# A change to a kernel

A Trainium2 kernel in raw Bass. Each change is traced through the code before it is run; then its result is given, and at the end why.

## The inputs

From the reference program:

~~~python
kernel_name = 'mk_metaformer_d1_conv_nchw256_225dac'
_drawn_inputs = setup_inputs
def setup_inputs(seed: int = 0):
    np.random.seed(seed)
    _w = jnp.asarray
    def _rec_inputs():
        import jax
        import jax.numpy as jnp
        _gk = jax.random.key(seed)
        x = -0.000125 + 0.9999 * jax.random.normal(jax.random.fold_in(_gk, 1), (32, 256, 64, 64), jnp.float32)
        return x
    x = _rec_inputs()
    def _L0_conv_setup():
        import jax, jax.numpy as jnp
        import numpy as np
        K = 2
        LAMBDA_ALPHA = 1.0
        LAMBDA_BETA = 0.5
        key = jax.random.key(seed)
        k1, k2, k3, k4, k5 = jax.random.split(key, 5)
        bs, C, H, W = (32, 256, 64, 64)
        R = 8
        hid = C // R
        x = jax.random.normal(k1, (bs, C, H, W), dtype=jnp.float32)
        w1 = jax.random.normal(k2, (hid, C), dtype=jnp.float32) * 0.05
        b1 = jnp.zeros((hid,), dtype=jnp.float32)
        w2 = jax.random.normal(k3, (K, 2 * C, hid), dtype=jnp.float32) * 0.05
        b2 = jax.random.normal(k4, (K, 2 * C), dtype=jnp.float32) * 0.05
        return {'x': x, 'w1': w1, 'b1': b1, 'w2': w2, 'b2': b2}
    _L0_conv_all = _L0_conv_setup()
    _L0_conv_in = {k: v for k, v in _L0_conv_all.items() if k in ('w1', 'b1', 'w2', 'b2', )}
    del _L0_conv_all
    def _L0_ffn_setup():
        import jax, jax.numpy as jnp
        import numpy as np
        B, S, D = (8, 4096, 256)
        H = 4 * D
        CAPACITY = 0.5
        key = jax.random.key(seed)
        ks = jax.random.split(key, 6)
        x = jax.random.normal(ks[0], (B, S, D), dtype=jnp.float32)
        attention_mask = jnp.zeros((B, 1, 1, S), dtype=jnp.float32)
        wr = jax.random.normal(ks[1], (D, 1), dtype=jnp.float32) * 0.02
        br = jnp.zeros((1,), dtype=jnp.float32)
        w1 = jax.random.normal(ks[2], (D, H), dtype=jnp.float32) * 0.02
        b1 = jnp.zeros((H,), dtype=jnp.float32)
        w2 = jax.random.normal(ks[3], (H, D), dtype=jnp.float32) * 0.02
        b2 = jnp.zeros((D,), dtype=jnp.float32)
        return {'x': x, 'attention_mask': attention_mask, 'wr': wr, 'br': br, 'w1': w1, 'b1': b1, 'w2': w2, 'b2': b2}
    _L0_ffn_all = _L0_ffn_setup()
    _L0_ffn_in = {k: v for k, v in _L0_ffn_all.items() if k in ('attention_mask', 'wr', 'br', 'w1', 'b1', 'w2', 'b2', )}
    del _L0_ffn_all
    return {
        "x": x,
        "L0_conv_w1": _L0_conv_in["w1"],
        "L0_conv_b1": _L0_conv_in["b1"],
        "L0_conv_w2": _L0_conv_in["w2"],
        "L0_conv_b2": _L0_conv_in["b2"],
        "L0_ffn_attention_mask": _L0_ffn_in["attention_mask"],
        "L0_ffn_wr": _L0_ffn_in["wr"],
        "L0_ffn_br": _L0_ffn_in["br"],
        "L0_ffn_w1": _L0_ffn_in["w1"],
        "L0_ffn_b1": _L0_ffn_in["b1"],
        "L0_ffn_w2": _L0_ffn_in["w2"],
        "L0_ffn_b2": _L0_ffn_in["b2"],
    }
def setup_inputs(seed=0):
    import zlib
    import numpy as np
    out = dict(_drawn_inputs(seed))
    spreads = {'L0_conv_b1': (0.0, 0.8), 'L0_ffn_b1': (0.0, 0.8), 'L0_ffn_b2': (0.0, 0.8)}
    factors = {'L0_conv_w1': 8.0,
     'L0_conv_w2': 8.0,
     'L0_conv_b2': 4.316,
     'L0_ffn_wr': 5.84,
     'L0_ffn_w1': 6.815,
     'L0_ffn_w2': 6.354}
    for name, (base, spread) in spreads.items():
        noise = np.random.default_rng([zlib.crc32(name.encode()), seed]).standard_normal(out[name].shape)
        drawn = base * np.exp(spread * noise) if base else spread * noise
        out[name] = jnp.asarray(drawn.astype(out[name].dtype))
    for name, factor in factors.items():
        out[name] = (out[name] * factor).astype(out[name].dtype)
    return out
~~~

## The kernel

This version passes the check below. Parts that the changes do not touch are left out, as marked.

~~~python
from contextlib import ExitStack
from concourse import mybir
from concourse.bass import IndirectOffsetOnAxis
ALU = mybir.AluOpType
ACT = mybir.ActivationFunctionType
F32 = mybir.dt.float32
F32R = mybir.dt.float32r
BF16 = mybir.dt.bfloat16
I32 = mybir.dt.int32
U32 = mybir.dt.uint32
AX_X = mybir.AxisListType.X
P = 128
DMA = 16
LAG = 2
G_RING = 3
AUX = 2
TURN = 3
X_RING = 4
EXTRA = 4
EPS_C = 1e-6
EPS_T = 1e-5
AT = dict(LT=-84.5, LTd=2, N1=-80, N1d=2, N1M=-64.5, NORM=-63, NORMd=1.1, SUM=-54, SE=-53.5,
          CV=-50, N2=-48.5, CVd=2.5, LX=-62, N2M=-29.5, TK=-27, TKd=1.4, ZS=-27.5, ZSd=1.5, RANK=-15.8,
          SC=-13.5, SCd=1.0)
def plan(chunks, fchunks, steps):
    slots = {e: [[] for _ in range(2 * steps)] for e in ("SP", "POOL", "PE", "ACT", "DVE")}
    def put(stage, k, **at):
        for engine, step in at.items():
            periods, slot = divmod(int(round(2 * step)), 2 * steps)
            slots[engine][slot].append((stage, -periods, k))
    hb = steps // fchunks
    for f in range(fchunks):
        t = hb * f
        put("RL", f, SP=t - 4 if f == 0 else t - 5)
        put("XN", f, ACT=t - 2.5)
        put("XT", f, PE=t - 1.5, ACT=t - 1.5, DVE=t - 1)
        put("FS", f, POOL=t + hb + 2.5)
    for k in range(chunks):
        t = AT["CV"] + AT["CVd"] * k
        put("LX", k, SP=AT["LX"] + AT["CVd"] * k)
        put("CV", k, PE=t, ACT=t, DVE=t + 0.5)
    for k in range(chunks):
        t = AT["N2"] + AT["CVd"] * k
        put("N2", k, PE=t, ACT=t, DVE=t + 0.5)
    for i in range(4):
        put("N2M", i, DVE=AT["N2M"] + 0.5 * i)
    for r in range(8):
        t = AT["TK"] + AT["TKd"] * r
        put("TK", r, DVE=t, PE=t + 0.5)
    put("RANK1", 0, DVE=AT["RANK"], PE=AT["RANK"] + 0.5)
    for i in range(2):
        put("RANK2", i, DVE=AT["RANK"] + 1 + 0.5 * i)
    for k in range(chunks):
        t = AT["ZS"] + AT["ZSd"] * k
        put("ZS", k, POOL=t)
        put("DO", k, SP=t + 1)
        put("SC", k, POOL=AT["SC"] + AT["SCd"] * k)
    for k in range(chunks):
        put("LT", k, SP=AT["LT"] + AT["LTd"] * k)
        put("N1", k, DVE=AT["N1"] + AT["N1d"] * k)
    for i in range(2):
        put("N1M", i, DVE=AT["N1M"] + 0.5 * i)
    for k in range(chunks):
        t = AT["NORM"] + AT["NORMd"] * k
        put("NORM", k, ACT=t, POOL=t + 0.5)
    put("SUM", 0, PE=AT["SUM"])
    t = AT["SE"]
    put("SE1", 0, DVE=t, PE=t + 0.5, ACT=t + 0.5)
    put("SE2", 0, DVE=t + 1, PE=t + 1.5)
    put("SE3", 0, DVE=t + 2, ACT=t + 2)
    put("SE4", 0, DVE=t + 2.5)
    return slots
def bank_uses(plan_, steps, offsets):
    uses = []
    for slot in range(2 * steps):
        for job in plan_["PE"][slot]:
            if job[1] in offsets and job[0] in ("XT", "N2", "CV"):
                uses += [job + (h,) for h in range(2)]
    return uses
def metaformer_kernel(nc, x, x_tokens, conv_w1, conv_b1, conv_w2, conv_b2, router_w, router_b, ffn_w1, ffn_b1,
                      ffn_w2, ffn_b2, consts, out):
    IMAGES, C, TOKENS = x.shape
    H = ffn_w1.shape[1]
    HALVES = C // P
    BLOCKS = TOKENS // P
    CHUNK = 512
    CHUNKS = TOKENS // CHUNK
    SLOTS = TOKENS // 2
    CHOSEN = SLOTS - 1
    FCHUNKS = SLOTS // CHUNK
    HB = H // P
    STEPS = FCHUNKS * HB
    KGROUPS = 4
    DIGITS = 15
    ROUNDS = 8
    ROWS = IMAGES * TOKENS
    OFFSET, SCALE, WEIGHT, ROW_ID = C, C + 1, C + 2, C + 3
    ROW = C + EXTRA
    FULL = (-1, 0, 1, 2, 3)
    AHEAD = max(FULL)
    assert IMAGES > 2 * AHEAD
    PLAN = plan(CHUNKS, FCHUNKS, STEPS)
# ... lines 103 to 105 left out
    with ctx:
        def sb(name, shape, dt):
            return ctx.enter_context(nc.sbuf_tensor(name, shape, dt))
        def sem(name):
            return ctx.enter_context(nc.semaphore(name))
        X = sb("X", [P, HALVES, X_RING * CHUNK], F32)
        T = [sb(f"T{q}", [P, BLOCKS, ROW], F32) for q in range(TURN)]
# ... lines 113 to 125 left out
        digits = sb("digits", [P, 4, DIGITS], F32)
        ones_f = sb("ones_f", [P, 1], F32)
        ones_b = sb("ones_b", [P, P], BF16)
        ones_r = sb("ones_r", [P, P], F32R)
        b2_pair = sb("b2_pair", [P, 2 * C], F32R)
        pair_mask = sb("pair_mask", [P, 2], F32)
        spare = sb("spare_row", [P, EXTRA], F32)
        out_row = sb("out_row", [P, BLOCKS], F32)
        cw1 = sb("cw1", [P, HALVES, P], F32)
        cb1 = sb("cb1", [P, 1], F32)
        cw2 = sb("cw2", [P, C], F32)
        cb2 = sb("cb2", [P, HALVES, KGROUPS], F32)
        rw = sb("rw", [P, HALVES], F32)
        rb = sb("rb", [P, 1], F32)
        rw_sum = sb("rw_sum", [P, 1], F32)
        fb1 = sb("fb1", [P, HB], F32)
        stats = [sb(f"stats{n}", [P, BLOCKS, 6], F32) for n in range(2)]
        norm_tmp = [sb(f"norm_tmp{i}", [P, BLOCKS], F32) for i in range(4)]
        tmp = [sb(f"tmp{i}", [P, BLOCKS], F32) for i in range(3)]
        offset1 = sb("offset1", [P, BLOCKS], F32)
        mean = [sb(f"mean{n}", [P, BLOCKS], F32) for n in range(2)]
        rstd = [sb(f"rstd{n}", [P, BLOCKS], F32) for n in range(2)]
        z_scale = sb("z_scale", [P, BLOCKS], F32)
        z_offset = sb("z_offset", [P, BLOCKS], F32)
        acc = sb("acc", [P, 4, C], F32)
        pooled = sb("pooled", [P, HALVES], F32)
        hid = sb("hid", [P, 1], F32)
        group_mask = sb("group_mask", [P, KGROUPS], F32)
        hid4 = sb("hid4", [P, KGROUPS], F32)
        pre = sb("pre", [P, HALVES, KGROUPS], F32)
        delta = sb("delta", [P, HALVES, KGROUPS], F32)
        coef = sb("coef", [P, HALVES, KGROUPS], F32)
        logit = sb("logit", [P, BLOCKS], F32)
        index = sb("index", [P, BLOCKS], U32)
        key_lo = sb("key_lo", [P, BLOCKS], U32)
        digit_key = sb("digit_key", [P, BLOCKS], F32)
        low_key = sb("low_key", [P, BLOCKS], F32)
        base = [sb(f"base{i}", [P, 1], F32) for i in range(2)]
        above = sb("above", [P, DIGITS, BLOCKS], BF16)
        count = sb("count", [P, DIGITS], BF16)
        junk = sb("junk", [P, DIGITS], F32)
        passed = sb("passed", [P, 1], F32)
        gt_eq = sb("gt_eq", [P, 2, BLOCKS], BF16)
        incl = [sb(f"incl{i}", [P, BLOCKS], F32) for i in range(2)]
        before = [sb(f"before{i}", [P, BLOCKS], F32) for i in range(2)]
        need = sb("need", [P, 1], F32)
        chosen = incl[0]
        ones_row = sb("ones_row", [P, BLOCKS], F32)
        psum = [ctx.enter_context(nc.psum_tensor(f"psum{i}", [P, 512], F32)) for i in range(8)]
        y_ps, h_ps, aux_ps = psum[0:2], psum[2:4], psum[4:4 + AUX]
        gate_ps, count_ps = psum[6], psum[7]
        POOL_COL, SE_COL, LOGIT_COL = 0, 16, 64
        CNT_COL, RANK_COL, RWS_COL = 0, 128, 300
        x_table = [nc.dram_tensor(f"x_table{q}", (SLOTS, ROW), F32).ap() for q in range(TURN)]
        s_const = sem("s_const")
        s_met = sem("s_met")
        s_wload = sem("s_wload")
        s_zero = sem("s_zero")
        s_zrow = sem("s_zrow")
        s_wsplit = sem("s_wsplit")
        s_rws = sem("s_rws")
        s_xt = [sem(f"s_xt{k}") for k in range(CHUNKS)]
        s_xin = [sem(f"s_xin{k}") for k in range(X_RING)]
        s_dense = [sem(f"s_dense{k}") for k in range(CHUNKS)]
        s_tok = sem("s_tok")
        s_copied = sem("s_copied")
        s_stat = [sem(f"s_stat{n}") for n in range(2)]
        s_mom = sem("s_mom")
        s_norm = sem("s_norm")
        s_acc = sem("s_acc")
        s_pool = sem("s_pool")
        s_pooled = sem("s_pooled")
        s_hid = sem("s_hid")
        s_hidr = sem("s_hidr")
        s_hid4 = sem("s_hid4")
        s_se = sem("s_se")
        s_pre = sem("s_pre")
        s_delta = sem("s_delta")
        s_coef = sem("s_coef")
        s_cv = sem("s_cv")
        s_branch = sem("s_branch")
        s_max = sem("s_max")
        s_x2 = sem("s_x2")
        s_logit = sem("s_logit")
        s_keys = sem("s_keys")
        s_zc = sem("s_zc")
        s_zs = sem("s_zs")
        s_cnt = sem("s_cnt")
        s_tot = sem("s_tot")
# ... lines 215 to 229 left out
        TAIL = 8
        FIRST_FULL, N_FULL = 1, IMAGES - AHEAD - 1
        class Period:
            def __init__(self, b, q, offsets, before, used):
                self.b, self.q, self.offsets = b, q, offsets
                self.full = offsets == FULL
                self.uses = bank_uses(PLAN, STEPS, offsets)
                self.before = before
                self.used = used
            def image(self, off):
                return self.b + off, (self.q + off) % TURN
            def jobs(self, engine, slot):
                return [job for job in PLAN[engine][slot] if job[1] in self.offsets]
            def tail(self):
                return [(kind, off - 1, k, h) for kind, off, k, h in (self.before + self.uses)[-TAIL:]]
            def index(self, use):
                if use in self.uses:
                    return self.uses.index(use)
                return self.before.index(use) - len(self.before)
            def bank(self, job, h=0):
                return aux_ps[(self.used + self.index(job + (h,))) % AUX]
            def bank_before(self, use):
                n = len(self.before) + self.uses.index(use) - AUX
                return (self.before + self.uses)[n] if n >= 0 else None
        def run(eng, period):
# ... lines 255 to 271 left out
            for b, offsets in ((last, (-1, 0, 1, 2)), (last + 1, (-1, 0, 1)), (last + 2, (-1, 0)), (last + 3, (-1,))):
                p = Period(b, b % TURN, offsets, tail, used)
                period(p)
                used, tail = used + len(p.uses), p.tail()
        def settled(eng):
            eng.sem_inc(s_met, 1)
        def later(b, least):
            return type(b) is not int or b >= least
        def tokens(k, n=CHUNK):
            return slice(k * n, (k + 1) * n)
        def g_place(q, s):
            return (q * STEPS + s) % G_RING
# ... lines 284 to 289 left out
        def _(sp):
            def load_tokens(b, q, k):
                sp.dma_start(T[q][:, 4 * k:4 * k + 4, 0:C], x_tokens[b, :, 4 * k:4 * k + 4, :]).then_inc(s_xt[k], DMA)
# ... lines 293 to 310 left out
            def period(p):
                for slot in range(2 * STEPS):
                    for kind, off, k in p.jobs("SP", slot):
# ... lines 314 to 325 left out
                        elif kind == "LX":
                            if later(b, 1) or k >= X_RING:
                                sp.wait_ge(s_logit, CHUNKS * b + k - X_RING + 1)
                                settled(sp)
                            sp.dma_start(X[:, :, tokens(k % X_RING)], xT[b, :, :, tokens(k)]
                                         ).then_inc(s_xin[k % X_RING], DMA)
                        elif kind == "DO":
                            sp.wait_ge(s_zs, CHUNKS * b + k + 1)
                            settled(sp)
                            sp.dma_start(oT[b, :, 4 * k:4 * k + 4, :], T[q][:, 4 * k:4 * k + 4, 0:C]
                                         ).then_inc(s_dense[k], DMA)
                        elif kind == "RL":
                            if k == 0:
                                sp.wait_ge(s_scat, DMA * BLOCKS * (b + 1))
                                settled(sp)
                            if later(b, 1) or k >= 2:
                                sp.wait_ge(s_y, 2 * (FCHUNKS * b + k - 1))
                                settled(sp)
                            sp.dma_start(rows[k % 2][:], x_table[q][k * CHUNK:(k + 1) * CHUNK, :]
                                         .rearrange("(p i) c -> p i c", i=4)).then_inc(s_rows[k % 2], DMA)
            run(sp, period)
            for k in range(CHUNKS):
                sp.wait_ge(s_dense[k], DMA * IMAGES)
            for r in range(2):
                sp.wait_ge(s_fs[r], DMA * 4 * (FCHUNKS // 2) * IMAGES)
        @block.gpsimd
        def _(pool):
            nc.gpsimd.memset(un[:], 0.0).then_inc(s_zero, 1)
            def stage(p, job):
                kind, off, k = job
                b, q = p.image(off)
                if kind == "NORM" and k > 0:
                    pool.wait_ge(s_norm, CHUNKS * b + k + 1)
                    settled(pool)
                    if k > 1:
                        pool.wait_ge(s_acc, (CHUNKS - 1) * b + k - 1)
                        settled(pool)
                    elif later(b, 1):
                        pool.wait_ge(s_pool, b)
                        settled(pool)
                    first = acc[:] if k > 1 else T[q][:, 0:4, 0:C]
                    nc.gpsimd.tensor_tensor(acc[:], first, T[q][:, 4 * k:4 * k + 4, 0:C], ALU.add).then_inc(s_acc, 1)
                elif kind == "ZS":
                    if k == 0:
                        pool.wait_ge(s_zc, b + 1)
                        settled(pool)
                    for j in range(4 * k, 4 * k + 4):
                        row = T[q][:, j, 0:C]
                        ins = nc.gpsimd.tensor_scalar(row, row, z_scale[:, j:j + 1], z_offset[:, j:j + 1],
                                                      ALU.mult, ALU.add)
                    ins.then_inc(s_zs, 1)
                elif kind == "SC":
                    if k == 0:
                        pool.wait_ge(s_index, b + 1)
                        settled(pool)
                        pool.wait_ge(s_zs, CHUNKS * (b + 1))
                        settled(pool)
                    for j in range(4 * k, 4 * k + 4):
                        pool.indirect_dma_start(
                            x_table[q], IndirectOffsetOnAxis(ap=index[:, j:j + 1], axis=0), T[q][:, j, :], None,
                            bounds_check=CHOSEN - 1, oob_is_err=False).then_inc(s_scat, DMA)
                elif kind == "FS":
                    if k == 0:
                        for c in range(CHUNKS):
                            pool.wait_ge(s_dense[c], DMA * (b + 1))
                            settled(pool)
                    pool.wait_ge(s_y, 2 * (FCHUNKS * b + k + 1))
                    settled(pool)
                    r = k % 2
                    for i in range(4):
                        pool.indirect_dma_start(
                            out, IndirectOffsetOnAxis(ap=row_id[r][:, i:i + 1], axis=0), y_out[r][:, i, :], None,
                            bounds_check=ROWS - 1, oob_is_err=False).then_inc(s_fs[r], DMA)
            def period(p):
                for slot in range(2 * STEPS):
                    for job in p.jobs("POOL", slot):
                        stage(p, job)
            run(pool, period)
        @block.tensor
        def _(pe):
            pe.wait_ge(s_const, DMA * 15)
            pe.wait_ge(s_wsplit, 1)
            for h in range(HALVES):
                rws = nc.tensor.matmul(count_ps[:, RWS_COL:RWS_COL + 1], ones_sq, rw[:, h:h + 1],
                                       start=(h == 0), stop=(h == HALVES - 1))
            rws.then_inc(s_rws, 1)
            def flip_block(out, src, **flags):
                return nc.tensor.matmul(out, src, ident[:], is_transpose=True, skip_group_check=True, **flags)
            def bank_of(p, job, h):
                last = p.bank_before(job + (h,))
                if last is not None:
                    kind, off, k, i = last
                    b = p.b + off
                    if kind == "N2":
                        pe.wait_ge(s_copied, 2 * CHUNKS * b + 2 * k + i + 1)
                    elif kind == "CV":
                        pe.wait_ge(s_max, 2 * CHUNKS * b + 2 * k + i + 1)
                    else:
                        pe.wait_ge(s_xslo, 2 * FCHUNKS * b + 2 * k + i + 1)
                return p.bank(job, h)
            def stage(p, job):
                kind, off, k = job
                b, q = p.image(off)
                if kind == "SUM":
                    pe.wait_ge(s_acc, (CHUNKS - 1) * (b + 1))
                    if later(b, 1):
                        pe.wait_ge(s_keys, b)
                    for h in range(HALVES):
                        for i in range(4):
                            m = nc.tensor.matmul(gate_ps[:, POOL_COL + h:POOL_COL + h + 1],
                                                 acc[:, i, h * P:(h + 1) * P], ones_f[:, 0:1],
                                                 start=(i == 0), stop=(i == 3))
                    m.then_inc(s_pool, 1)
                elif kind == "SE1":
                    pe.wait_ge(s_pooled, b + 1)
                    for h in range(HALVES):
                        m = nc.tensor.matmul(gate_ps[:, SE_COL:SE_COL + 1], cw1[:, h, :], pooled[:, h:h + 1],
                                             start=(h == 0), stop=(h == HALVES - 1))
                    m.then_inc(s_hid, 1)
                elif kind == "SE2":
                    pe.wait_ge(s_hid4, b + 1)
                    for h in range(HALVES):
                        col = SE_COL + 1 + KGROUPS * h
                        m = nc.tensor.matmul(gate_ps[:, col:col + KGROUPS], cw2[:, h * P:(h + 1) * P], hid4[:],
                                             start=True, stop=True)
                    m.then_inc(s_se, 1)
                elif kind == "CV":
                    for h in range(HALVES):
                        bank = bank_of(p, job, h)
                        for i in range(4):
                            t = flip_block(bank[:, tokens(i, P)], T[q][:, 4 * k + i, h * P:(h + 1) * P],
                                           start=(i == 0), stop=True)
                        t.then_inc(s_cv, 1)
                elif kind == "N2":
                    pe.wait_ge(s_x2, 2 * CHUNKS * b + 2 * k + 2)
                    for i in range(2):
                        bank = bank_of(p, job, i)
# ... lines 463 to 474 left out
                elif kind == "TK":
                    pe.wait_ge(s_cnt, (ROUNDS + 1) * b + k + 1)
                    nc.tensor.matmul(count_ps[:, CNT_COL:CNT_COL + DIGITS], ones_b[:], count[:],
                                     start=True, stop=True).then_inc(s_tot, 1)
                elif kind == "RANK1":
                    pe.wait_ge(s_cnt, (ROUNDS + 1) * (b + 1))
                    both = gt_eq[:].rearrange("p a j -> p (a j)")
                    nc.tensor.matmul(count_ps[:, RANK_COL:RANK_COL + 2 * BLOCKS], tri[:], both,
                                     start=True, stop=True)
                    nc.tensor.matmul(count_ps[:, RANK_COL + 2 * BLOCKS:RANK_COL + 4 * BLOCKS], ones_b[:], both,
                                     start=True, stop=True).then_inc(s_tot, 1)
                elif kind == "XT":
                    pe.wait_ge(s_un, FCHUNKS * b + k + 1)
                    for h in range(HALVES):
                        bank = bank_of(p, job, h)
# ... lines 490 to 493 left out
            def first_product(p, s):
                h, f, bank = s % HB, s // HB, h_ps[s % 2]
                if h == 0:
                    pe.wait_ge(s_xslo, 2 * FCHUNKS * p.b + 2 * f + 2)
                if s >= 2 or -1 in p.offsets:
                    pe.wait_ge(s_g, STEPS * p.b + s - 1)
                n = 0
                for half in range(HALVES):
# ... lines 502 to 506 left out
            def second_product(b, q, s):
                h, f, r = s % HB, s // HB, g_place(q, s)
                pe.wait_ge(s_g, STEPS * b + s + 1)
                for i in range(4):
                    half = i // 2
                    if h == 0 and i % 2 == 0:
                        if later(b, 1) or f > 0:
                            pe.wait_ge(s_y, 2 * (FCHUNKS * b + f) - 1 + half)
                        nc.tensor.matmul(y_ps[half][:], ones_r[:], b2_pair[:], start=True, stop=False,
                                         skip_group_check=True)
# ... lines 517 to 535 left out
        def _(act):
            def stage(p, job):
                kind, off, k = job
                b, q = p.image(off)
                if kind == "N2":
                    for i in range(2):
                        n = 2 * k + i
                        act.wait_ge(s_tok, 2 * CHUNKS * b + n + 1)
                        nc.scalar.copy(T[q][:, 2 * n:2 * n + 2, 0:C],
                                       p.bank(job, i)[:].rearrange("p (j c) -> p j c", j=2)).then_inc(s_copied, 1)
                elif kind == "NORM":
                    if k == 0:
                        act.wait_ge(s_mom, b + 1)
                    for j in range(4 * k, 4 * k + 4):
                        row = T[q][:, j, 0:C]
                        a = nc.scalar.activation(row, row, ACT.Identity, bias=offset1[:, j:j + 1],
                                                 scale=rstd[0][:, j:j + 1])
                    a.then_inc(s_norm, 1)
                elif kind == "SE1":
                    act.wait_ge(s_hid, b + 1)
                    nc.scalar.activation(hid[:], gate_ps[:, SE_COL:SE_COL + 1], ACT.Relu, bias=cb1[:, 0:1],
                                         scale=1.0 / TOKENS).then_inc(s_hidr, 1)
                elif kind == "SE3":
                    act.wait_ge(s_pre, b + 1)
                    nc.scalar.activation(delta[:], pre[:], ACT.Tanh, scale=0.5).then_inc(s_delta, 1)
                elif kind == "CV":
                    if k == 0:
                        act.wait_ge(s_coef, b + 1)
                    for h in range(HALVES):
                        act.wait_ge(s_cv, 2 * CHUNKS * b + 2 * k + h + 1)
                        if k:
                            act.wait_ge(s_x2, 2 * CHUNKS * b + 2 * k + h - 1)
                        nc.scalar.activation(branch[h][:], p.bank(job, h)[:], ACT.Identity,
                                             bias=coef[:, h, 3:4], scale=coef[:, h, 2:3]).then_inc(s_branch, 1)
                elif kind == "XN":
                    act.wait_ge(s_rows[k % 2], DMA * (FCHUNKS // 2 * b + k // 2 + 1))
                    if later(b, 1) or k > 0:
                        act.wait_ge(s_xs, 2 * (FCHUNKS * b + k))
                    for i in range(4):
                        a = nc.scalar.activation(un[:, i, :], rows[k % 2][:, i, 0:C], ACT.Identity,
                                                 bias=rows[k % 2][:, i, OFFSET:OFFSET + 1],
                                                 scale=rows[k % 2][:, i, SCALE:SCALE + 1])
                    a.then_inc(s_un, 1)
                elif kind == "XT":
                    for h in range(HALVES):
                        act.wait_ge(s_xs, 2 * FCHUNKS * b + 2 * k + h + 1)
                        nc.scalar.copy(xs_hi[k % 2][:, h, :], p.bank(job, h)[:]).then_inc(s_xshi, 1)
            def period(p):
                for s in range(STEPS):
                    if 0 in p.offsets:
                        act.wait_ge(s_h, STEPS * p.b + s + 1)
                        bank, h = h_ps[s % 2], s % HB
                        nc.scalar.activation(g[g_place(p.q, s)][:], bank[:], ACT.Gelu_apprx_tanh,
                                             bias=fb1[:, h:h + 1]).then_inc(s_g, 1)
                    for job in p.jobs("ACT", 2 * s) + p.jobs("ACT", 2 * s + 1):
                        stage(p, job)
            act.wait_ge(s_const, DMA * 15)
            act.wait_ge(s_zrow, 2 * TURN * DMA)
            run(act, period)
        @block.vector
        def _(dve):
            chain = {"before": 0, "here": 0}
            def mark(ins):
                chain["here"] += 1
                ins.then_inc(s_chain, 1)
                return chain["before"] + chain["here"]
            def link(ins):
                dve.wait_ge(s_chain, mark(ins))
            nc.vector.memset(ones_f[:], 1.0)
            nc.vector.memset(ones_sq, 1.0)
            nc.vector.memset(ones_row[:], 1.0)
            nc.vector.memset(ones_r[:].bitcast(F32), 1.0)
            nc.vector.memset(ones_b[:], 1.0).then_inc(s_zero, 1)
            dve.wait_ge(s_const, DMA * 15)
            nc.vector.tensor_copy(tri[:], tri_f).then_inc(s_wsplit, 1)
            dve.wait_ge(s_rws, 1)
            link(nc.vector.tensor_scalar(rw_sum[:], count_ps[:, RWS_COL:RWS_COL + 1], -1.0, None, ALU.mult))
            def split_weights():
                dve.wait_ge(s_wload, 2 * DMA)
                nc.vector.tensor_copy(w1_hi[:], w1_raw)
                link(nc.vector.tensor_copy(b2_pair[:], b2_raw))
                nc.vector.tensor_tensor(w1_lo[:], w1_raw, w1_hi[:].bitcast(F32), ALU.subtract)
                link(nc.vector.tensor_tensor(b2_raw, b2_raw, b2_pair[:].bitcast(F32), ALU.subtract))
                link(nc.vector.tensor_scalar(b2_raw, b2_raw, pair_mask[:, 1:2], None, ALU.mult))
                link(nc.vector.scalar_tensor_tensor(b2_pair[:], b2_pair[:].bitcast(F32), pair_mask[:, 0:1], b2_raw,
                                                    ALU.mult, ALU.add))
                dve.sem_inc(s_wsplit, 1)
            def newton(n, steps):
                a, v, u, r = norm_tmp[0][:], norm_tmp[2][:], norm_tmp[3][:], rstd[n][:]
                for _ in range(steps):
                    link(nc.vector.tensor_tensor(a, r, r, ALU.mult))
                    link(nc.vector.scalar_tensor_tensor(u, a, -0.5, v, ALU.mult, ALU.mult))
                    link(nc.vector.scalar_tensor_tensor(r, u, 1.5, r, ALU.add, ALU.mult))
            def moments(n, b, eps):
                a, d, v, u = (t[:] for t in norm_tmp)
                m, r, st = mean[n][:], rstd[n][:], stats[n]
                dve.wait_ge(s_stat[n], b + 1)
                nc.vector.tensor_tensor(d, st[:, :, 1], st[:, :, 4], ALU.subtract)
                nc.vector.tensor_tensor(a, st[:, :, 1], st[:, :, 4], ALU.add)
# ... lines 635 to 641 left out
            def digit_found(b, k):
                dve.wait_ge(s_tot, (ROUNDS + 1) * b + k + 1)
                link(nc.vector.tensor_scalar(junk[:], count_ps[:, CNT_COL:CNT_COL + DIGITS], float(CHOSEN), None,
                                             ALU.is_ge, ALU.add, accum_out=passed[:]))
                link(nc.vector.scalar_tensor_tensor(base[(k + 1) % 2][:], passed[:], 16.0 ** (3 - k % 4),
                                                    base[k % 2][:], ALU.mult, ALU.add))
            def round_keys(b, q):
                dve.wait_ge(s_logit, CHUNKS * (b + 1))
                nc.vector.tensor_tensor(tmp[0][:], rstd[1][:], gate_ps[:, LOGIT_COL:LOGIT_COL + BLOCKS],
                                        ALU.mult).then_inc(s_keys, 1)
                link(nc.vector.tensor_tensor(tmp[1][:], rstd[1][:], mean[1][:], ALU.mult))
                dve.wait_ge(s_keys, b + 1)
                link(nc.vector.scalar_tensor_tensor(tmp[2][:], tmp[1][:], rw_sum[:, 0:1], tmp[0][:],
                                                    ALU.mult, ALU.add))
# ... lines 656 to 666 left out
            def stage(p, job):
                kind, off, k = job
                b, q = p.image(off)
                if kind == "N1":
                    dve.wait_ge(s_xt[k], DMA * (b + 1))
                    for j in range(4 * k, 4 * k + 4):
                        ins = nc.vector.bn_stats(stats[0][:, j, :], T[q][:, j, 0:C])
                    if k == CHUNKS - 1:
                        ins.then_inc(s_stat[0], 1)
                elif kind == "N2":
                    for n in (2 * k, 2 * k + 1):
                        dve.wait_ge(s_copied, 2 * CHUNKS * b + n + 1)
                        for j in (2 * n, 2 * n + 1):
                            ins = nc.vector.bn_stats(stats[1][:, j, :], T[q][:, j, 0:C])
                    if k == CHUNKS - 1:
                        ins.then_inc(s_stat[1], 1)
                elif kind == "N1M" and k == 0:
                    moments(0, b, EPS_C)
                elif kind == "N1M":
                    newton(0, 2)
                    nc.vector.scalar_tensor_tensor(offset1[:], mean[0][:], -1.0, rstd[0][:],
                                                   ALU.mult, ALU.mult).then_inc(s_mom, 1)
                elif kind == "SE1":
                    dve.wait_ge(s_pool, b + 1)
                    nc.vector.tensor_copy(pooled[:], gate_ps[:, POOL_COL:POOL_COL + HALVES]).then_inc(s_pooled, 1)
                elif kind == "SE2":
                    dve.wait_ge(s_hidr, b + 1)
                    nc.vector.tensor_scalar(hid4[:], group_mask[:], hid[:, 0:1], None, ALU.mult).then_inc(s_hid4, 1)
                elif kind == "SE3":
                    dve.wait_ge(s_se, b + 1)
                    nc.vector.tensor_tensor(
                        pre[:],
                        gate_ps[:, SE_COL + 1:SE_COL + 1 + 2 * KGROUPS].rearrange("p (h k) -> p h k", h=HALVES),
                        cb2[:], ALU.add).then_inc(s_pre, 1)
                elif kind == "SE4":
                    dve.wait_ge(s_delta, b + 1)
                    nc.vector.tensor_scalar(coef[:, :, 0], delta[:, :, 0], 1.0, None, ALU.add)
                    nc.vector.tensor_copy(coef[:, :, 2], delta[:, :, 2])
                    link(nc.vector.tensor_scalar(coef[:, :, 1], delta[:, :, 1], 0.5, 1.0, ALU.mult, ALU.add))
                    nc.vector.scalar_tensor_tensor(coef[:, :, 3], delta[:, :, 3], 0.5, coef[:, :, 1],
                                                   ALU.mult, ALU.subtract).then_inc(s_coef, 1)
                elif kind == "CV":
                    for h in range(HALVES):
                        dve.wait_ge(s_branch, 2 * CHUNKS * b + 2 * k + h + 1)
                        nc.vector.scalar_tensor_tensor(branch[h][:], p.bank(job, h)[:], coef[:, h, 0:1],
                                                       branch[h][:], ALU.mult, ALU.max).then_inc(s_max, 1)
                    dve.wait_ge(s_xin[k % X_RING], DMA * (CHUNKS // X_RING * b + k // X_RING + 1))
                    for h in range(HALVES):
                        at = X[:, h, tokens(k % X_RING)]
                        dve.wait_ge(s_max, 2 * CHUNKS * b + 2 * k + h + 1)
                        nc.vector.scalar_tensor_tensor(at, branch[h][:], coef[:, h, 1:2], at,
                                                       ALU.add, ALU.add).then_inc(s_x2, 1)
# ... lines 719 to 722 left out
                elif kind == "N2M" and k == 2:
                    m, r, inv = mean[1][:], rstd[1][:], norm_tmp[0][:]
                    if later(b, 1):
                        dve.wait_ge(s_zs, CHUNKS * b)
                    nc.vector.scalar_tensor_tensor(z_offset[:], m, -1.0, r, ALU.mult, ALU.mult)
                    link(nc.vector.tensor_scalar(z_scale[:], r, 1.0, None, ALU.add))
                    link(nc.vector.reciprocal(inv, z_scale[:]))
                    link(nc.vector.tensor_tensor(T[q][:, :, SCALE], r, inv, ALU.mult))
                    nc.vector.scalar_tensor_tensor(T[q][:, :, OFFSET], m, -1.0, T[q][:, :, SCALE],
                                                   ALU.mult, ALU.mult).then_inc(s_zc, 1)
                elif kind == "N2M":
                    round_keys(b, q)
# ... lines 735 to 757 left out
                elif kind == "RANK2" and k == 0:
                    dve.wait_ge(s_tot, (ROUNDS + 1) * (b + 1))
                    for i in range(2):
                        n = RANK_COL + (2 + i) * BLOCKS
# ... lines 762 to 770 left out
                    for i in range(2):
                        n = RANK_COL + i * BLOCKS
                        ins = nc.vector.tensor_tensor(before[i][:], tmp[i][:], count_ps[:, n:n + BLOCKS], ALU.add)
                    ins.then_inc(s_before, 1)
                    dve.wait_ge(s_before, b + 1)
                elif kind == "RANK2":
                    nc.vector.scalar_tensor_tensor(tmp[0][:], before[1][:], need[:, 0:1], gt_eq[:, 1, :],
# ... lines 778 to 784 left out
                    if later(b, 1):
                        dve.wait_ge(s_scat, DMA * BLOCKS * b)
                    nc.vector.tensor_tensor(index[:], tmp[2][:], tmp[1][:], ALU.add).then_inc(s_index, 1)
                    nc.vector.tensor_scalar(out_row[:], out_row[:], float(TOKENS), None, ALU.add)
                    dve.wait_ge(s_index, b + 1)
                elif kind == "XT":
                    for h in range(HALVES):
                        dve.wait_ge(s_xshi, 2 * FCHUNKS * b + 2 * k + h + 1)
                        nc.vector.tensor_tensor(xs_lo[k % 2][:, h, :], p.bank(job, h)[:],
                                                xs_hi[k % 2][:, h, :].bitcast(F32), ALU.subtract).then_inc(s_xslo, 1)
            def add_rows(b, q, f):
                r = f % 2
                if later(b, 1) or f >= 2:
                    dve.wait_ge(s_fs[r], DMA * 4 * (FCHUNKS // 2 * b + f // 2))
                nc.vector.tensor_copy(row_id[r][:], rows[r][:, :, ROW_ID].bitcast(U32))
                for half in range(2):
                    dve.wait_ge(s_mm2, 2 * (FCHUNKS * b + f) + half + 1)
                    for n in range(2):
                        i = 2 * half + n
                        ins = nc.vector.scalar_tensor_tensor(
                            y_out[r][:, i, :], y_ps[half][:, n * C:(n + 1) * C], rows[r][:, i, WEIGHT:WEIGHT + 1],
                            rows[r][:, i, 0:C], ALU.mult, ALU.add)
                    ins.then_inc(s_y, 1)
            def period(p):
                if p.full:
# ... lines 810 to 826 left out
def kernel(x, L0_conv_w1, L0_conv_b1, L0_conv_w2, L0_conv_b2, L0_ffn_attention_mask, L0_ffn_wr, L0_ffn_br,
# ... lines 828 to 844 left out
    consts = np.concatenate([
        np.eye(P), np.triu(np.ones((P, P)), 1),
        np.tile(np.outer([4096, 256, 16, 1], np.arange(1, digits + 1)).reshape(1, -1), (P, 1)),
        np.kron(np.eye(groups), np.ones((relu_h, 1))), first_two, last_row,
        np.arange(n_tokens).reshape(P, blocks)], axis=1).astype(np.float32)
    fb2 = np.zeros((P, 2 * channels), np.float32)
    fb2[0:2] = np.tile(a["fb2"], (2, 2))
    xc = np.asarray(x).reshape(images, channels, n_tokens)
    arrays = {
        "x": xc,
        "x_tokens": xc.reshape(images, channels, blocks, P).transpose(0, 3, 2, 1),
        "conv_w1": np.tile(a["w1"].T, (1, groups)),
        "conv_b1": np.tile(a["b1"], groups)[:, None],
# ... lines 858 to 860 left out
        "router_b": np.tile(a["br"], P)[:, None],
# ... lines 862 to 870 left out
    args = {k: nc.dram_tensor(k, v.shape, _mybir.dt.from_np(v.dtype), kind="ExternalInput").ap()
            for k, v in arrays.items()}
    out = nc.dram_tensor("out", (images * n_tokens, channels), F32, kind="ExternalOutput").ap()
# ... lines 874 to 878 left out
~~~

## The check

Each version is built for the chip and then run in the instruction-level simulator with its race detector on. The run must end, and the outputs must be finite and agree with the reference within bounds. A version can fail by a data race, a semaphore race, a deadlock, NaN or inf, wrong values, a read of memory that it has not written, or a refusal by the build. The simulator fills memory that was never written with NaN and refuses most reads of bytes that still belong to an earlier tile.

## Change 1, to the kernel above

~~~diff
--- before.py
+++ after.py
@@ -52,7 +52,7 @@
         put("RANK2", i, DVE=AT["RANK"] + 1 + 0.5 * i)
     for k in range(chunks):
         t = AT["ZS"] + AT["ZSd"] * k
-        put("ZS", k, POOL=t)
+        put("ZS", k, DVE=t)
         put("DO", k, SP=t + 1)
         put("SC", k, POOL=AT["SC"] + AT["SCd"] * k)
     for k in range(chunks):
@@ -62,8 +62,9 @@
         put("N1M", i, DVE=AT["N1M"] + 0.5 * i)
     for k in range(chunks):
         t = AT["NORM"] + AT["NORMd"] * k
-        put("NORM", k, ACT=t, POOL=t + 0.5)
-    put("SUM", 0, PE=AT["SUM"])
+        put("NORM", k, ACT=t)
+    put("NORM", 0, PE=AT["SUM"])
+    put("SUM", 0, DVE=AT["SUM"] + 0.5, PE=AT["SUM"] + 0.5)
     t = AT["SE"]
     put("SE1", 0, DVE=t, PE=t + 0.5, ACT=t + 0.5)
     put("SE2", 0, DVE=t + 1, PE=t + 1.5)
@@ -74,7 +75,7 @@
     uses = []
     for slot in range(2 * steps):
         for job in plan_["PE"][slot]:
-            if job[1] in offsets and job[0] in ("XT", "N2", "CV"):
+            if job[1] in offsets and job[0] in ("XT", "N2", "CV", "NORM"):
                 uses += [job + (h,) for h in range(2)]
     return uses
 def metaformer_kernel(nc, x, x_tokens, conv_w1, conv_b1, conv_w2, conv_b2, router_w, router_b, ffn_w1, ffn_b1,
@@ -147,7 +148,8 @@
         rstd = [sb(f"rstd{n}", [P, BLOCKS], F32) for n in range(2)]
         z_scale = sb("z_scale", [P, BLOCKS], F32)
         z_offset = sb("z_offset", [P, BLOCKS], F32)
-        acc = sb("acc", [P, 4, C], F32)
+        ones_c = sb("ones_c", [P, 32], F32)
+        sums = sb("sums", [P, 2, C], F32)
         pooled = sb("pooled", [P, HALVES], F32)
         hid = sb("hid", [P, 1], F32)
         group_mask = sb("group_mask", [P, KGROUPS], F32)
@@ -192,7 +194,8 @@
         s_stat = [sem(f"s_stat{n}") for n in range(2)]
         s_mom = sem("s_mom")
         s_norm = sem("s_norm")
-        s_acc = sem("s_acc")
+        s_part = sem("s_part")
+        s_sums = sem("s_sums")
         s_pool = sem("s_pool")
         s_pooled = sem("s_pooled")
         s_hid = sem("s_hid")
@@ -354,27 +357,7 @@
             def stage(p, job):
                 kind, off, k = job
                 b, q = p.image(off)
-                if kind == "NORM" and k > 0:
-                    pool.wait_ge(s_norm, CHUNKS * b + k + 1)
-                    settled(pool)
-                    if k > 1:
-                        pool.wait_ge(s_acc, (CHUNKS - 1) * b + k - 1)
-                        settled(pool)
-                    elif later(b, 1):
-                        pool.wait_ge(s_pool, b)
-                        settled(pool)
-                    first = acc[:] if k > 1 else T[q][:, 0:4, 0:C]
-                    nc.gpsimd.tensor_tensor(acc[:], first, T[q][:, 4 * k:4 * k + 4, 0:C], ALU.add).then_inc(s_acc, 1)
-                elif kind == "ZS":
-                    if k == 0:
-                        pool.wait_ge(s_zc, b + 1)
-                        settled(pool)
-                    for j in range(4 * k, 4 * k + 4):
-                        row = T[q][:, j, 0:C]
-                        ins = nc.gpsimd.tensor_scalar(row, row, z_scale[:, j:j + 1], z_offset[:, j:j + 1],
-                                                      ALU.mult, ALU.add)
-                    ins.then_inc(s_zs, 1)
-                elif kind == "SC":
+                if kind == "SC":
                     if k == 0:
                         pool.wait_ge(s_index, b + 1)
                         settled(pool)
@@ -420,21 +403,35 @@
                         pe.wait_ge(s_copied, 2 * CHUNKS * b + 2 * k + i + 1)
                     elif kind == "CV":
                         pe.wait_ge(s_max, 2 * CHUNKS * b + 2 * k + i + 1)
+                    elif kind == "NORM":
+                        pe.wait_ge(s_sums, 2 * b + i + 1)
                     else:
                         pe.wait_ge(s_xslo, 2 * FCHUNKS * b + 2 * k + i + 1)
                 return p.bank(job, h)
             def stage(p, job):
                 kind, off, k = job
                 b, q = p.image(off)
-                if kind == "SUM":
-                    pe.wait_ge(s_acc, (CHUNKS - 1) * (b + 1))
+                if kind == "NORM":
+                    for h in range(2):
+                        bank = bank_of(p, job, h)
+                        for c in range(CHUNKS // 2):
+                            chunk = CHUNKS // 2 * h + c
+                            pe.wait_ge(s_norm, CHUNKS * b + chunk + 1)
+                            for i in range(4):
+                                m = nc.tensor.matmul(bank[32 * i:32 * (i + 1), 0:C], ones_c[:],
+                                                     T[q][:, 4 * chunk + i, 0:C], start=(c == 0),
+                                                     stop=(c == CHUNKS // 2 - 1), tile_position=(0, 32 * i),
+                                                     skip_group_check=True)
+                        m.then_inc(s_part, 1)
+                elif kind == "SUM":
+                    pe.wait_ge(s_sums, 2 * (b + 1))
                     if later(b, 1):
                         pe.wait_ge(s_keys, b)
                     for h in range(HALVES):
-                        for i in range(4):
+                        for n in range(2):
                             m = nc.tensor.matmul(gate_ps[:, POOL_COL + h:POOL_COL + h + 1],
-                                                 acc[:, i, h * P:(h + 1) * P], ones_f[:, 0:1],
-                                                 start=(i == 0), stop=(i == 3))
+                                                 sums[:, n, h * P:(h + 1) * P], ones_f[:, 0:1],
+                                                 start=(n == 0), stop=(n == 1))
                     m.then_inc(s_pool, 1)
                 elif kind == "SE1":
                     pe.wait_ge(s_pooled, b + 1)
@@ -603,6 +600,8 @@
                 dve.wait_ge(s_chain, mark(ins))
             nc.vector.memset(ones_f[:], 1.0)
             nc.vector.memset(ones_sq, 1.0)
+            nc.vector.memset(ones_c[:, 1:32], 0.0)
+            nc.vector.memset(ones_c[:, 0:1], 1.0)
             nc.vector.memset(ones_row[:], 1.0)
             nc.vector.memset(ones_r[:].bitcast(F32), 1.0)
             nc.vector.memset(ones_b[:], 1.0).then_inc(s_zero, 1)
@@ -686,6 +685,18 @@
                     newton(0, 2)
                     nc.vector.scalar_tensor_tensor(offset1[:], mean[0][:], -1.0, rstd[0][:],
                                                    ALU.mult, ALU.mult).then_inc(s_mom, 1)
+                elif kind == "SUM":
+                    for h in range(2):
+                        dve.wait_ge(s_part, 2 * b + h + 1)
+                        nc.vector.tensor_copy(sums[:, h, :], p.bank(("NORM", off, 0), h)[:, 0:C]).then_inc(s_sums, 1)
+                elif kind == "ZS":
+                    if k == 0:
+                        dve.wait_ge(s_zc, b + 1)
+                    for j in range(4 * k, 4 * k + 4):
+                        row = T[q][:, j, 0:C]
+                        ins = nc.vector.tensor_scalar(row, row, z_scale[:, j:j + 1], z_offset[:, j:j + 1],
+                                                      ALU.mult, ALU.add)
+                    ins.then_inc(s_zs, 1)
                 elif kind == "SE1":
                     dve.wait_ge(s_pool, b + 1)
                     nc.vector.tensor_copy(pooled[:], gate_ps[:, POOL_COL:POOL_COL + HALVES]).then_inc(s_pooled, 1)
~~~

### Trace

1. Hunks in order.
- `plan`: "ZS" moves from POOL to DVE at the same times. "NORM" loses its POOL half. New `put("NORM", 0, PE=AT["SUM"])`. "SUM" is put on DVE and PE half a step later.
- `bank_uses`: "NORM" jobs of PE join the rotation over `aux_ps` (two banks).
- SBUF: `acc` (4096 B) leaves; `ones_c` (128 B) and `sums` (2048 B) enter, so space shrinks.
- Semaphores: `s_acc` leaves; `s_part` and `s_sums` enter.
- Pool: the `acc` adds and ZS are removed with their waits on `s_norm`, `s_acc`, `s_pool`, `s_zc`.
- PE: `bank_of` gains a NORM case; NORM column-tiled matmuls are new; SUM contracts `sums` in two matmuls per half.
- DVE: two memsets for `ones_c`, a SUM stage, a ZS stage.

2. Sizes: CHUNKS 8, FCHUNKS 4, HB 8, STEPS 32, 64 half-step slots. PE NORM: 2*(-54) = -108, giving slot 20, offset 2. SUM: -107, giving slot 21, offset 2, on both engines. SE1 on DVE is slot 21 too, put after SUM, so DVE runs SUM and then SE1. SE1 on PE is slot 22. ACT NORM k=7 is at -55.3, rounded to -111, slot 17, offset 2.

3. Does DVE name the right bank? The PE job is ("NORM", 2, 0), uses ("NORM", 2, 0, h). DVE asks `p.bank(("NORM", off, 0), h)` with off = 2, the same period, so `index` finds that use. Every PE aux job adds two uses, so `used` and the index stay even at h=0, and h=0 and h=1 take different banks.

4. Bank rotation near slot 20. PE aux users by slot: N2 k=7 at 2, XT f=1 at 13, NORM at 20, CV k=0 at 28, XT f=2 at 29. NORM's `bank_before` is XT f=1, offset 0, so it waits `s_xslo` at 8b+2+i+1. DVE XT f=1 sits at slot 14 and raises it. That read is the last of the bank, and it itself waited for ACT through `s_xshi`. CV k=0 then waits `s_sums` at 2b+i+1. For image 0: 1 for bank h=0, 2 for h=1; DVE raises once per copy. For image 10: 21 and 22. For image 31: 63 and 64. The counts match.

5. NORM matmuls, first trip: h=0, c=0, chunk 0, `wait_ge(s_norm, 8b+1)`. Four outputs `bank[32i:32i+32, 0:256]`, stationary [128,32], moving [128,256], fp32. N=256 fp32 is 1 KiB, within a bank. Last trip: h=1, c=3, chunk 7, wait 8b+8. The rows read are 4*chunk+i = 0..31, each once.

6. Does start in one quadrant clear another's sum? The first matmul of each quadrant is at c=0 with start; c=1..3 add. By the Trainium skill on PSUM, the clear covers the bank times the written quadrants, and groups in different quadrants are independent. Each output covers exactly one quadrant. No loss.

7. Is the operand form legal? Output partition 32i agrees with `tile_position=(0, 32 * i)`; K is the full 128 rows from partition 0. The tiles are column tiles of one row tile, which that same page lets share a bank on disjoint partitions. Nothing in the form is against a rule.

8. `s_part` rides only on the last matmul of a half. The Trainium skill on TensorE says matmuls complete in program order, so the wait at 2b+h+1 covers all sixteen. DVE then copies 128 partitions x 256 columns, all written. While DVE reads bank h=0, PE writes the other bank.

9. Arithmetic. `ones_c` column 0 is 1 and columns 1:32 are 0, so rows 0, 32, 64, 96 hold sums and the rest hold 0. SUM multiplies `sums[:, n, h*P:(h+1)*P]` by `ones_f` for n=0,1 and so adds the eight partial sums. The total is over all 4096 tokens, which `scale=1.0 / TOKENS` expects. Values agree with the old path apart from rounding.

10. Who fills `ones_c` before PE reads it? The memsets precede `tensor_copy(tri[:], tri_f).then_inc(s_wsplit, 1)` on the in-order DVE, and PE starts with `wait_ge(s_wsplit, 1)`.

11. `sums` reused: DVE's write for image b+1 waits for `s_part` 2(b+1)+1, raised by a PE matmul issued after SUM of image b. Completion order on PE puts the old reads first. PE's read waits `s_sums` 2(b+1), both copies.

12. `gate_ps`: PE SUM keeps `wait_ge(s_keys, b)`; round_keys of image b-1 stands at slot 8, before 21. DVE SE1 still waits `s_pool`. The pooled column has no new user.

13. ZS on DVE: slots 9, 12, 15, 18, 21, 24, 27, 30, offset 1. N2M k=2 is slot 7. Are `z_scale` and `z_offset` visible? `wait_ge(s_zc, b + 1)` at k=0 follows the last N2M k=2 operation; `z_offset` and `z_scale` came before it. Later chunks follow on the same queue. The operands are SBUF fp32, in place over the identical pattern, legal on DVE.

14. Readers of the rows: DO waits `s_zs` 8b+k+1, raised after the fourth row; SC waits 8(b+1), and `s_index` for the index. SCALE and OFFSET were finished before `s_zc`, hence before `s_zs`. ACT's copies into T precede through `s_copied`, `s_stat[1]`, moments. N2M's `wait_ge(s_zs, CHUNKS * b)` is now DVE waiting on its own earlier work, already issued, so it can be met.

15. Removed Pool waits: were they holding T? PE now reads T directly after `s_norm`. ACT's N2 overwrite waits `s_tok`, raised by PE after NORM in order. The next load of T into that slot comes after later readers, but its waits are in lines left out; ZS to DO to `s_dense` and SC to `s_scat` still exist.

16. Deadlock at slot 21? PE NORM (20) needs ACT slot 17 and DVE slot 14. DVE SUM (21) needs PE slot 20, as DVE SE1 already did. DVE's other jobs in 21 come first: TK r=4 needs PE slot 19; ZS k=4 needs nothing new. PE SUM (21) needs DVE SUM (21). The new tightness: PE is held in slot 21 until DVE gets there, and DVE `add_rows` for f=0 falls near there. It needs `s_mm2` for s=7, which with LAG 2 would be about step 9. The placement in `period` is left out on both engines. FS f=0 at slot 21 waits for that `s_y`, which suggests `add_rows` at about step 10. No printed line closes a cycle.

17. Semaphore sources: `s_part` only PE, `s_sums` only DVE, `s_zs` only DVE. `s_chain` gets no new marks, so its loop count is unaffected.

18. Weighing: no certain fault appears. The riskiest new access is DVE's copy of the NORM bank, closed by `dve.wait_ge(s_part, 2 * b + h + 1)` with `pe.wait_ge(s_sums, 2 * b + i + 1)` ahead of reuse. The remaining doubt is the unseen placement of `add_rows`, and the builder's view of the column-tiled fp32 matmuls. The forecast is a pass.

Verdict before the run: it passes the check (chance of passing: 82 in 100).

### Result

The version passed the check. It also gave the right result on a Trainium2 chip.

## Why change 1 passed

A near version failed with a data race:

~~~text
PsumBankConflict: PSUM bank conflict (core 0): DVE READ(psum6) and the earlier PE WRITE(psum6) both use PSUM bank 6, partitions 0-31, and nothing orders them: the earlier instruction is PE instruction #237 and engine DVE is only synchronized with PE instructions through #232.
Prior Instruction I-3012 :  PE Matmult wait:S[s_norm]>=10 out=[dt.float32@psum6_set+256:[[512, 32], [1, 256]]] in=[dt.float32@T1_set+1040:[[8320, 128], [1, 256]], dt.float32@ones_c_set:[[32, 128], [1, 32]]] start_tensor_calc=False stop_tensor_calc=False tile_size=(128, 32) tile_position=(0, 0) 
[cut]
~~~

From that version to this one (the hunks that bear on the fault; one other is left out):

~~~diff
--- before.py
+++ after.py
@@ -63,6 +63,7 @@
     for k in range(chunks):
         t = AT["NORM"] + AT["NORMd"] * k
-        put("NORM", k, ACT=t, PE=t + 1.5)
-    put("SUM", 0, DVE=AT["SUM"], PE=AT["SUM"] + 0.5)
+        put("NORM", k, ACT=t)
+    put("NORM", 0, PE=AT["SUM"])
+    put("SUM", 0, DVE=AT["SUM"] + 0.5, PE=AT["SUM"] + 0.5)
     t = AT["SE"]
     put("SE1", 0, DVE=t, PE=t + 0.5, ACT=t + 0.5)
@@ -75,5 +76,5 @@
     for slot in range(2 * steps):
         for job in plan_["PE"][slot]:
-            if job[1] in offsets and job[0] in ("XT", "N2", "CV"):
+            if job[1] in offsets and job[0] in ("XT", "N2", "CV", "NORM"):
                 uses += [job + (h,) for h in range(2)]
     return uses
@@ -176,5 +177,5 @@
         y_ps, h_ps, aux_ps = psum[0:2], psum[2:4], psum[4:4 + AUX]
         gate_ps, count_ps = psum[6], psum[7]
-        POOL_COL, SE_COL, LOGIT_COL, SUM_COL = 0, 16, 64, 256
+        POOL_COL, SE_COL, LOGIT_COL = 0, 16, 64
         CNT_COL, RANK_COL, RWS_COL = 0, 128, 300
         x_table = [nc.dram_tensor(f"x_table{q}", (SLOTS, ROW), F32).ap() for q in range(TURN)]
@@ -403,4 +404,6 @@
                     elif kind == "CV":
                         pe.wait_ge(s_max, 2 * CHUNKS * b + 2 * k + i + 1)
+                    elif kind == "NORM":
+                        pe.wait_ge(s_sums, 2 * b + i + 1)
                     else:
                         pe.wait_ge(s_xslo, 2 * FCHUNKS * b + 2 * k + i + 1)
@@ -410,20 +413,24 @@
                 b, q = p.image(off)
                 if kind == "NORM":
-                    pe.wait_ge(s_norm, CHUNKS * b + k + 1)
-                    if k == 0 and later(b, 1):
-                        pe.wait_ge(s_sums, b)
-                    for i in range(4):
-                        m = nc.tensor.matmul(gate_ps[32 * i:32 * (i + 1), SUM_COL:SUM_COL + C], ones_c[:],
-                                             T[q][:, 4 * k + i, 0:C], start=(k == 0), stop=(k == CHUNKS - 1),
-                                             tile_position=(0, 32 * i), skip_group_check=True)
-                    if k == CHUNKS - 1:
+                    for h in range(2):
+                        bank = bank_of(p, job, h)
+                        for c in range(CHUNKS // 2):
+                            chunk = CHUNKS // 2 * h + c
+                            pe.wait_ge(s_norm, CHUNKS * b + chunk + 1)
+                            for i in range(4):
+                                m = nc.tensor.matmul(bank[32 * i:32 * (i + 1), 0:C], ones_c[:],
+                                                     T[q][:, 4 * chunk + i, 0:C], start=(c == 0),
+                                                     stop=(c == CHUNKS // 2 - 1), tile_position=(0, 32 * i),
+                                                     skip_group_check=True)
                         m.then_inc(s_part, 1)
                 elif kind == "SUM":
-                    pe.wait_ge(s_sums, b + 1)
+                    pe.wait_ge(s_sums, 2 * (b + 1))
                     if later(b, 1):
                         pe.wait_ge(s_keys, b)
                     for h in range(HALVES):
-                        m = nc.tensor.matmul(gate_ps[:, POOL_COL + h:POOL_COL + h + 1], sums[:, h * P:(h + 1) * P],
-                                             ones_f[:, 0:1], start=True, stop=True)
+                        for n in range(2):
+                            m = nc.tensor.matmul(gate_ps[:, POOL_COL + h:POOL_COL + h + 1],
+                                                 sums[:, n, h * P:(h + 1) * P], ones_f[:, 0:1],
+                                                 start=(n == 0), stop=(n == 1))
                     m.then_inc(s_pool, 1)
                 elif kind == "SE1":
@@ -680,6 +687,7 @@
                                                    ALU.mult, ALU.mult).then_inc(s_mom, 1)
                 elif kind == "SUM":
-                    dve.wait_ge(s_part, b + 1)
-                    nc.vector.tensor_copy(sums[:], gate_ps[:, SUM_COL:SUM_COL + C]).then_inc(s_sums, 1)
+                    for h in range(2):
+                        dve.wait_ge(s_part, 2 * b + h + 1)
+                        nc.vector.tensor_copy(sums[:, h, :], p.bank(("NORM", off, 0), h)[:, 0:C]).then_inc(s_sums, 1)
                 elif kind == "ZS":
                     if k == 0:
~~~

The easiest place to break was the bank that collects the token sums over many chunks while other engines read nearby columns. In the near version the NORM matmuls wrote `gate_ps[32 * i:32 * (i + 1), SUM_COL:SUM_COL + C]`, in psum6. The named one waits for s_norm>=10 = 8*1+1+1: image 1, chunk 1, partitions 0-31. The plan puts it on PE in slot 7, offset 2.

The DVE read is likely that of `round_keys` for image 0, slot 8, offset 1, at `LOGIT_COL`. It waits only for `s_logit`, raised before that matmul. The message gives the rule: same bank, same partitions, nothing orders them. The columns differ, but the Trainium skill on PSUM also guards by bank and quadrant.

Here "NORM" joins `bank_uses`, so its matmuls write an `aux_ps` bank. DVE copies it after `dve.wait_ge(s_part, 2 * b + h + 1)`, and the next user waits at `pe.wait_ge(s_sums, 2 * b + i + 1)`. Of the token sums, only the small SUM products still go into `gate_ps`, behind `pe.wait_ge(s_keys, b)`, which DVE raises when its logit read is done. That wait stood in the near version too, but after the NORM matmuls, so it did not cover them.

The race on a chip was not run.

The trace in hindsight. Steps 4, 8 and 12 decided it: the rotation waits, the `s_part` wait, and `s_keys` still ahead of PE SUM with round_keys in slot 8 before slot 21. Step 12 passes briefly over `gate_ps`, the bank where the near version failed.

Steps 15 and 16 leaned on left-out lines: the waits before the next load of T, and the place of `add_rows`, guessed at about step 10. The result settles the doubt about a cycle and about the builder's view of the column-tiled fp32 matmuls: the build took them, the simulator ran to the end, and the chip's result was right.

To carry over. When a long accumulation moves into PSUM, check its bank for every other engine's access in the same quadrants, other columns included, over the whole span of slots, and find what orders each one against every matmul of the accumulation there, the first included, not only against a later one.
